# Raw-Bass two-layer GNN kernel: on-chip segment search, packed edge rows, tiled edge softmax with carry across tiles, mean aggregation and layer norms

A Trainium2 kernel in raw Bass, reviewed for correctness before it was run.

## The reference

~~~python
import numpy as np
import jax
import jax.numpy as jnp
def _softmax(x, axis=-1):
    return jax.nn.softmax(x, axis=axis)
def _gelu(x):
    return jax.nn.gelu(x, approximate=True)
def _silu(x):
    return jax.nn.silu(x)
def _sigmoid(x):
    return jax.nn.sigmoid(x)
def _layernorm(x, axis=-1, eps=1e-05):
    m = jnp.mean(x, axis=axis, keepdims=True)
    v = jnp.var(x, axis=axis, keepdims=True)
    return (x - m) / jnp.sqrt(v + eps)
def _scatter_add(tgt, idx, src, axis=0):
    return tgt.at[idx].add(src)
def _segment_sum(src, seg, n):
    return jax.ops.segment_sum(src, seg, n)
kernel_name = 'mk_gnn_resnorm_d2_gnn_r16_fe69d6'
def setup_inputs(seed: int=0):
    np.random.seed(seed)
    _w = jnp.asarray
    def _rec_inputs():
        import jax
        import jax.numpy as jnp
        _gk = jax.random.key(seed)
        x = -0.0004402 + 1 * jax.random.normal(jax.random.fold_in(_gk, 1), (6250, 16), jnp.float32)
        src = jax.random.randint(jax.random.fold_in(_gk, 2), (200000,), 0, 6250, jnp.int32)
        dst = jax.random.randint(jax.random.fold_in(_gk, 3), (200000,), 0, 6250, jnp.int32)
        _o = jnp.argsort(dst, stable=True)
        src = src[_o]
        dst = dst[_o]
        edge_attr_16 = -3.57403e-05 + 0.999761 * jax.random.normal(jax.random.fold_in(_gk, 12), (200000, 16), jnp.float32)
        return (x, src, dst, edge_attr_16)
    x, src, dst, edge_attr_16 = _rec_inputs()
    def _L0_gnn_setup():
        import jax, jax.numpy as jnp
        import numpy as np
        N_NODES = 1875
        N_EDGES = 18750
        IN_FEATS = 16
        OUT_FEATS = 16
        EDGE_DIM = 16
        key = jax.random.key(seed)
        ks = jax.random.split(key, 8)
        feat = jax.random.normal(ks[0], (N_NODES, IN_FEATS), dtype=jnp.float32)
        efeat = jax.random.normal(ks[1], (N_EDGES, EDGE_DIM), dtype=jnp.float32)
        W_msg = jax.random.normal(ks[2], (EDGE_DIM, IN_FEATS * OUT_FEATS), dtype=jnp.float32) * 0.1
        b_msg = jnp.zeros((IN_FEATS * OUT_FEATS,), dtype=jnp.float32)
        W_attn = jax.random.normal(ks[3], (EDGE_DIM, IN_FEATS * OUT_FEATS), dtype=jnp.float32) * 0.1
        b_attn = jnp.zeros((IN_FEATS * OUT_FEATS,), dtype=jnp.float32)
        src = jax.random.randint(ks[4], (N_EDGES,), 0, N_NODES, dtype=jnp.int32)
        dst = jax.random.randint(ks[5], (N_EDGES,), 0, N_NODES, dtype=jnp.int32)
        return {'feat': feat, 'efeat': efeat, 'W_msg': W_msg, 'b_msg': b_msg, 'W_attn': W_attn, 'b_attn': b_attn, 'src': src, 'dst': dst}
    _L0_gnn_all = _L0_gnn_setup()
    _L0_gnn_in = {k: v for k, v in _L0_gnn_all.items() if k in ('W_msg', 'b_msg', 'W_attn', 'b_attn')}
    del _L0_gnn_all
    def _L1_gnn_setup():
        import jax, jax.numpy as jnp
        import numpy as np
        N_NODES = 6250
        N_EDGES = 200000
        D_FEAT = 16
        key = jax.random.key(seed)
        k1, k2, k3 = jax.random.split(key, 3)
        x = jax.random.normal(k1, (N_NODES, D_FEAT), dtype=jnp.float32)
        edge_index = jax.random.randint(k2, (2, N_EDGES), 0, N_NODES, dtype=jnp.int64)
        edge_attr = jax.random.normal(k3, (N_EDGES, D_FEAT), dtype=jnp.float32)
        return {'x': x, 'edge_index': edge_index, 'edge_attr': edge_attr}
    _L1_gnn_all = _L1_gnn_setup()
    _L1_gnn_in = {k: v for k, v in _L1_gnn_all.items() if k in ()}
    del _L1_gnn_all
    return {'x': x, 'src': src, 'dst': dst, 'edge_attr_16': edge_attr_16, 'L0_gnn_W_msg': _L0_gnn_in['W_msg'], 'L0_gnn_b_msg': _L0_gnn_in['b_msg'], 'L0_gnn_W_attn': _L0_gnn_in['W_attn'], 'L0_gnn_b_attn': _L0_gnn_in['b_attn']}
def reference(x, src, dst, edge_attr_16, L0_gnn_W_msg, L0_gnn_b_msg, L0_gnn_W_attn, L0_gnn_b_attn):
    import jax
    import jax.numpy as jnp
    def _L0_gnn_ref(feat, efeat, W_msg, b_msg, W_attn, b_attn, src, dst):
        import jax, jax.numpy as jnp
        import numpy as np
        N_NODES = 1875
        N_EDGES = 18750
        IN_FEATS = 16
        OUT_FEATS = 16
        EDGE_DIM = 16
        N, in_f = feat.shape
        E = efeat.shape[0]
        w_m = (efeat @ W_msg + b_msg).reshape(E, in_f, -1)
        w_a = (efeat @ W_attn + b_attn).reshape(E, in_f, -1)
        h_src = feat[src][:, :, None]
        e1 = w_m * h_src
        e2 = w_a * h_src
        seg_max = jax.ops.segment_max(e2, dst, num_segments=N)
        ex = jnp.exp(e2 - seg_max[dst])
        denom = jax.ops.segment_sum(ex, dst, num_segments=N)
        attn = ex / denom[dst]
        ft = jax.ops.segment_sum(e1 * attn, dst, num_segments=N)
        return ft.sum(axis=1)
    def _L1_gnn_ref(x, edge_index, edge_attr):
        import jax, jax.numpy as jnp
        import numpy as np
        N_NODES = 6250
        N_EDGES = 200000
        D_FEAT = 16
        nb_node = x.shape[0]
        dst = edge_index[1]
        sums = jax.ops.segment_sum(edge_attr, dst, num_segments=nb_node)
        counts = jax.ops.segment_sum(jnp.ones((edge_attr.shape[0],), dtype=edge_attr.dtype), dst, num_segments=nb_node)
        denom = jnp.where(counts > 0, counts, jnp.ones_like(counts))
        return sums / denom[:, None]
    edge_index = jnp.stack([src, dst])
    x = _layernorm(x + _L0_gnn_ref(x, edge_attr_16, L0_gnn_W_msg, L0_gnn_b_msg, L0_gnn_W_attn, L0_gnn_b_attn, src, dst), axis=-1)
    x = _layernorm(x + _L1_gnn_ref(x, edge_index, edge_attr_16), axis=-1)
    return x
_drawn_inputs = setup_inputs
def setup_inputs(seed=0):
    import zlib
    import numpy as np
    out = dict(_drawn_inputs(seed))
    spreads = {'L0_gnn_b_msg': (0.0, 0.1), 'L0_gnn_b_attn': (0.0, 0.1)}
    factors = {}
    for name, (base, spread) in spreads.items():
        noise = np.random.default_rng([zlib.crc32(name.encode()), seed]).standard_normal(out[name].shape)
        drawn = base * np.exp(spread * noise) if base else spread * noise
        out[name] = jnp.asarray(drawn.astype(out[name].dtype))
    for name, factor in factors.items():
        out[name] = (out[name] * factor).astype(out[name].dtype)
    return out
~~~

## The kernel

A first version; none has passed the check yet.

The kernel finds each node's edge range by a two-level count over the sorted `dst`, then packs every node's edges into rows of eight slots. Each 128-row tile gathers edge records and source features and builds the edge weights with one K=100 bf16 matmul over a three-way split. It takes a segmented running max by scans on transposed data, then sums exponentials and messages per node with an equality-matrix matmul. A node that spans tiles is carried through `SEL`, a rescale factor and the `DNS` ring, and only its last row is scattered to `DTD`. A final pass divides, adds the residuals, averages edge attributes by degree and applies both layer norms.

~~~python
import concourse.bass as bass
from concourse import mybir
from contextlib import ExitStack
N = 6250
E = 200000
L = 8
NC = 49
NP = 128 * NC
EB = 512
NB = 391
EC = 1563
EP = 128 * EC
NT = 239
RC = 240
NR = 128 * RC
RW = 41
DW = 528
K = 100
BIG = -1.0e35
NONE = 100000.0
PADS = -1.0e30
def gnn_kernel(nc, xt, dst, src, ea, wc, cst, out):
    f32, bf16, i32 = mybir.dt.float32, mybir.dt.bfloat16, mybir.dt.int32
    ALU, ACT, AX = mybir.AluOpType, mybir.ActivationFunctionType, mybir.AxisListType
    RECD = nc.dram_tensor("rec_d", [EP, RW], i32, kind="Internal").ap()
    RTD = nc.dram_tensor("rt_d", [NR, 4], f32, kind="Internal").ap()
    NIDD = nc.dram_tensor("nid_d", [NR + 2], f32, kind="Internal").ap()
    E0D = nc.dram_tensor("e0_d", [NR], f32, kind="Internal").ap()
    CND = nc.dram_tensor("cn_d", [NR], f32, kind="Internal").ap()
    MKD = nc.dram_tensor("mk_d", [RC, 384], f32, kind="Internal").ap()
    DTD = nc.dram_tensor("dt_d", [NP, DW], f32, kind="Internal").ap()
    ctx = ExitStack()
    with ctx:
        def sb(name, shape, dt=f32):
            return ctx.enter_context(nc.sbuf_tensor(name, shape, dt))
        def sem(name):
            return ctx.enter_context(nc.semaphore(name))
        CS = sb("CS", [128, 692])
        IDN, TRI, E127 = CS[:, 0:128], CS[:, 128:256], CS[:, 256:257]
        NVAL, RID, IO8 = CS[:, 257:307], CS[:, 307:547], CS[:, 547:555]
        SENT, ONE = CS[0:1, 555:557], CS[0:1, 557:685]
        IDB = sb("IDB", [128, 128], bf16)
        FI = sb("FI", [1, NB], i32)
        FF = sb("FF", [1, NB])
        FB = sb("FB", [128, NB])
        JK = sb("JK", [128, 512])
        BC = sb("BC", [128, 50])
        QF = sb("QF", [128, 50])
        QI = sb("QI", [128, 50], i32)
        EM = sb("EM", [128, 3, L * 512])
        BL = EM[:, 1, 0:4 * EB].bitcast(i32).rearrange("p (b e) -> p b e", b=4)
        BF = EM[:, 1, 4 * EB:8 * EB].rearrange("p (b e) -> p b e", b=4)
        CB = sb("CB", [128, 50])
        SS = sb("SS", [128, 50])
        DG = sb("DG", [128, NC])
        T1 = sb("T1", [128, NC])
        TI = sb("TI", [128, NC], i32)
        TJ = sb("TJ", [128, NC], i32)
        NRW = sb("NRW", [128, NC])
        INC = sb("INC", [128, NC])
        OFF = sb("OFF", [128, 1])
        NV = sb("NV", [128, NC, 4])
        SI = sb("SI", [128, NC], i32)
        ZR = sb("ZR", [128, RC])
        M1 = EM[:, 2, 0:960]
        RT = EM[:, 2, 960:1920].rearrange("p (c w) -> p c w", w=4)
        F4 = EM[:, 2, 1920:2880].rearrange("p (w c) -> p w c", w=4)
        F5 = EM[:, 2, 2880:3840].rearrange("p (w c) -> p w c", w=4)
        CX = sb("CX", [4, 132])
        CT = sb("CT", [4, 128])
        CY = sb("CY", [128, 4])
        R1 = sb("R1", [128, RC])
        R2 = sb("R2", [128, RC])
        R3 = sb("R3", [128, RC])
        RE = sb("RE", [128, RC])
        RCN = sb("RCN", [128, RC])
        RN = sb("RN", [128, RC])
        TN = sb("TN", [120, 2, 130])
        TE = sb("TE", [120, 2, 128])
        TC = sb("TC", [120, 2, 128])
        TS = sb("TS", [120, 2, 128])
        MKT = sb("MKT", [120, 2, 384])
        NID = sb("NID", [128, RC])
        E0 = sb("E0", [128, RC], i32)
        CNT = sb("CNT", [128, RC])
        SX = sb("SX", [128, RC], i32)
        INV = EM[:, 0, 2176:4096].rearrange("p (c j) -> p c j", j=L)
        VAL = sb("VAL", [128, RC, L])
        INI = sb("INI", [128, RC, L], i32)
        FLG = sb("FLG", [128, RC, L], bf16)
        DI = sb("DI", [128, DW])
        WF = sb("WF", [17, 512])
        WH = sb("WH", [17, 3, 512], bf16)
        WD = sb("WD", [17, 512])
        FLW = sb("FLW", [1, 512], bf16)
        WS = sb("WS", [K, 512], bf16)
        CH = 66
        chunks = [(o, min(CH, EC - o)) for o in range(0, EC, CH)]
        XI = EM[:, 0, 0:2 * CH * 16].rearrange("p (b c k) -> p b c k", b=2, k=16)
        SR = sb("SR", [128, EC], i32)
        XD = EM[:, 0, 2 * CH * 16:3 * CH * 16].rearrange("p (c k) -> p c k", k=16)
        RB = sb("RB", [128, 2, CH, RW], i32)
        REC = sb("REC", [128, 3, L * RW], i32)
        IX = sb("IX", [128, 3, L], i32)
        H = sb("H", [128, 3, L * 16])
        XP = sb("XP", [128, 2, L, K], bf16)
        LT = sb("LT", [K, 2, L * 128], bf16)
        MX = sb("MX", [128, 256])
        MF = sb("MF", [128, 256])
        MT = sb("MT", [128, 2, 256])
        MK = sb("MK", [128, 3, 384])
        U = sb("U", [128, 3, 128])
        SEL = sb("SEL", [128, 3, 128])
        DL = sb("DL", [128, 2])
        DR = sb("DR", [128, 2])
        AL = sb("AL", [128, 2])
        DNS = sb("DNS", [128, 4, DW])
        DSC = sb("DSC", [128, 512])
        EV = sb("EV", [128, L, 16])
        EA = sb("EA", [128, 4, 16])
        EB2 = sb("EB2", [128, 2, 16])
        ES = sb("ES", [128, 2, 16])
        DTT = EM[:, 0, 0:4 * DW].rearrange("p (b w) -> p b w", w=DW)
        RCP = sb("RCP", [128, 256])
        PRD = sb("PRD", [128, 256])
        FT = sb("FT", [128, NC, 16])
        SA = sb("SA", [128, NC, 16])
        XN = sb("XN", [128, NC, 16])
        Y = sb("Y", [128, NC, 16])
        Y2 = sb("Y2", [128, NC, 16])
        ST = sb("ST", [128, 4, NC])
        RCN2 = sb("RCN2", [128, NC])
        PW = ctx.enter_context(nc.psum_tensor("PW", [128, 4, 512], f32))
        PTB = ctx.enter_context(nc.psum_tensor("PTB", [128, L * 128], bf16))
        PMB = ctx.enter_context(nc.psum_tensor("PMB", [128, 512], f32))
        PDN = ctx.enter_context(nc.psum_tensor("PDN", [128, 512], f32))
        PAL = ctx.enter_context(nc.psum_tensor("PAL", [128, 512], f32))
        names = """d_cs d_f d_w d_w2 d_sr d_i0 d_i1 d_i2 d_rt d_sc0 d_rl d_s1 d_tl d_mkd d_out d_xn
            v_id v_p v_pc v_q v_blk v_rr v_tr v_rb v_w v_x1 v_x3
            v_mult v_rmax v_u v_scan v_del v_sev v_gm v_cm v_sub v_e v_z
            p_f p_o p_x p_y p_t p_T p_W p_mT p_S p_MB p_al p_sum
            a_w a_blk a_x0 a_x2 a_xp a_T a_exp a_rel a_al a_dn a_z a_sa
            g_m g_idx g_ev""".split()
        S = {n: sem(n) for n in names}
        d_xi = [sem(f"d_xi{i}") for i in range(2)]
        d_ro = [sem(f"d_ro{i}") for i in range(2)]
        d_bl = [sem(f"d_bl{i}") for i in range(4)]
        d_rec = [sem(f"d_rec{i}") for i in range(3)]
        d_h = [sem(f"d_h{i}") for i in range(3)]
        d_mk = [sem(f"d_mk{i}") for i in range(3)]
        d_st = [sem(f"d_st{i}") for i in range(4)]
        d_dt = [sem(f"d_dt{i}") for i in range(4)]
        nq = len(chunks)
        block = ctx.enter_context(nc.Block())
        @block.sync
        def _(sp):
            sp.dma_start(CS[:, :], cst).then_inc(S["d_cs"], 16)
            sp.dma_start(FI[:, :], dst.rearrange("(b e) -> e b", e=EB)[0:1, :],
                         allow_slow_non_contiguous=True).then_inc(S["d_f"], 16)
            sp.dma_start(WF[:, :], wc).then_inc(S["d_w"], 16)
            sp.dma_start(SR[:, :], src.rearrange("(p c) -> p c", c=EC)).then_inc(S["d_sr"], 16)
            eav = ea.rearrange("(p c) k -> p c k", c=EC)
            recv = RECD.rearrange("(p c) w -> p c w", c=EC)
            def load(q):
                o, n = chunks[q]
                if q >= 2:
                    sp.wait_ge(S["a_x0"], 4 * (q - 2) + 4)
                    sp.wait_ge(S["v_x1"], q - 1)
                sp.dma_start(XI[:, q % 2, 0:n, :], eav[:, o:o + n, :]).then_inc(d_xi[q % 2], 16)
            load(0)
            load(1)
            for q, (o, n) in enumerate(chunks):
                sp.wait_ge(S["a_x0"], 4 * q + 4)
                sp.wait_ge(S["v_x3"], q + 1)
                sp.dma_start(recv[:, o:o + n, :], RB[:, q % 2, 0:n, :]).then_inc(d_ro[q % 2], 16)
                if q == 0:
                    sp.wait_ge(S["a_w"], 2)
                    sp.wait_ge(S["v_w"], 2)
                    sp.wait_ge(S["g_m"], 5)
                    for k, part in enumerate((0, 0, 0, 1, 1, 2)):
                        sp.dma_start(WS[16 * k:16 * k + 16, :], WH[0:16, part, :]).then_inc(S["d_w2"], 16)
                    for k in range(3):
                        sp.dma_start(WS[96 + k:97 + k, :], WH[16:17, k, :]).then_inc(S["d_w2"], 16)
                    sp.dma_start(WS[99:100, :], FLW[:, :]).then_inc(S["d_w2"], 16)
                    sp.wait_ge(S["g_m"], 8)
                    sp.dma_start(RTD.rearrange("(p c) w -> p (c w)", c=RC), M1[:, :]).then_inc(S["d_i0"], 16)
                    for c in range(NC):
                        sp.dma_start(DTD[128 * c:128 * c + 128, :], DI[:, :]).then_inc(S["d_i1"], 16)
                if q + 2 < nq:
                    load(q + 2)
            sp.wait_ge(S["d_sc0"], 16 * NC)
            sp.dma_start(RT[:, :, :], RTD.rearrange("(p c) w -> p c w", c=RC)).then_inc(S["d_rl"], 16)
            sp.wait_ge(S["v_rr"], 3)
            sp.dma_start(E0D.rearrange("(p c) -> p c", c=RC), RE[:, :]).then_inc(S["d_s1"], 16)
            sp.dma_start(CND.rearrange("(p c) -> p c", c=RC), RCN[:, :]).then_inc(S["d_s1"], 16)
            sp.dma_start(NIDD[1:NR + 1].rearrange("(p c) -> p c", c=RC), RN[:, :]).then_inc(S["d_s1"], 16)
            sp.dma_start(NIDD[0:1].unsqueeze(0), SENT[:, 0:1]).then_inc(S["d_s1"], 16)
            sp.dma_start(NIDD[NR + 1:NR + 2].unsqueeze(0), SENT[:, 1:2]).then_inc(S["d_s1"], 16)
            sp.wait_ge(S["d_s1"], 80)
            v0 = NIDD[0:NR].rearrange("(h t r) -> t h r", h=2, r=128)
            v1 = NIDD[2:NR + 2].rearrange("(h t r) -> t h r", h=2, r=128)
            sp.dma_start(TN[:, :, 0:128], v0).then_inc(S["d_tl"], 16)
            sp.dma_start(TN[:, :, 128:130], v1[:, :, 126:128]).then_inc(S["d_tl"], 16)
            sp.dma_start(TE[:, :, :], E0D.rearrange("(h t r) -> t h r", h=2, r=128)).then_inc(S["d_tl"], 16)
            sp.dma_start(TC[:, :, :], CND.rearrange("(h t r) -> t h r", h=2, r=128)).then_inc(S["d_tl"], 16)
            sp.wait_ge(S["v_tr"], 6)
            sp.dma_start(MKD.rearrange("(h t) r -> t h r", h=2), MKT[:, :, :]).then_inc(S["d_mkd"], 16)
            sp.wait_ge(S["d_mkd"], 16)
            sp.dma_start(XN[:, :, :], xt[0:NP, :].rearrange("(p c) k -> p c k", c=NC)).then_inc(S["d_xn"], 16)
            for t in range(NT):
                if t >= 3:
                    sp.wait_ge(S["v_scan"], 4 * (t - 3) + 4)
                    sp.wait_ge(S["v_u"], 2 * (t - 3) + 2)
                sp.dma_start(MK[:, t % 3, :], MKD[t:t + 1, :].broadcast_to([128, 384])).then_inc(d_mk[t % 3], 16)
            for b in range(4):
                sp.wait_ge(d_st[b], 16 * len(range(b, NT, 4)))
            dtv = DTD.rearrange("(p c) w -> p c w", c=NC)
            for c in range(NC):
                if c >= 4:
                    sp.wait_ge(S["v_e"], 3 * (c - 4) + 2)
                    sp.wait_ge(S["a_sa"], c - 3)
                sp.dma_start(DTT[:, c % 4, :], dtv[:, c, :]).then_inc(d_dt[c % 4], 16)
            sp.wait_ge(S["v_z"], 99)
            sp.dma_start(out[0:127 * NC, :].rearrange("(p c) k -> p c k", c=NC), Y2[0:127, :, :]).then_inc(S["d_out"], 16)
            sp.dma_start(out[127 * NC:N, :].unsqueeze(0), Y2[127:128, 0:N - 127 * NC, :]).then_inc(S["d_out"], 16)
            sp.wait_ge(S["d_out"], 32)
        @block.gpsimd
        def _(g):
            g.memset(FLW[:, :], 0.0).then_inc(S["g_m"], 1)
            g.wait_ge(S["g_m"], 1)
            flv = FLW[:, :].rearrange("p (i a o) -> p i a o", a=2, o=16)
            g.memset(M1[:, :], -1.0).then_inc(S["g_m"], 1)
            g.memset(DI[:, :], 0.0).then_inc(S["g_m"], 1)
            g.wait_ge(S["g_m"], 3)
            div = DI[:, 0:512].rearrange("p (i a o) -> p i a o", a=2, o=16)
            g.memset(div[:, :, 0, :], 1.0).then_inc(S["g_m"], 1)
            g.memset(flv[:, :, 0, :], PADS).then_inc(S["g_m"], 1)
            g.memset(ZR[:, :], 0.0).then_inc(S["g_m"], 1)
            g.memset(XP[:, :, :, 96:99], 1.0).then_inc(S["g_m"], 1)
            g.memset(CX[:, 0:1], -1.0).then_inc(S["g_m"], 1)
            dv = dst.rearrange("(b e) -> b e", e=EB)
            for c in range(50):
                g.wait_ge(S["v_q"], c // 10 + 1)
                if c >= 4:
                    g.wait_ge(S["a_blk"], c - 3)
                g.indirect_dma_start(BL[:, c % 4, :], None, dv,
                                     bass.IndirectOffsetOnAxis(ap=QI[:, c:c + 1], axis=0)).then_inc(d_bl[c % 4], 16)
            g.wait_ge(S["v_pc"], 1)
            g.wait_ge(S["d_i0"], 16)
            for c in range(NC):
                g.indirect_dma_start(RTD, bass.IndirectOffsetOnAxis(ap=SI[:, c:c + 1], axis=0), NV[:, c, :], None,
                                     bounds_check=NR - 1, oob_is_err=False).then_inc(S["d_sc0"], 16)
            g.wait_ge(S["v_rb"], 3)
            for b in range(2):
                g.wait_ge(d_ro[b], 16 * len(range(b, nq, 2)))
            g.wait_ge(S["d_i1"], 16 * NC)
            def rows(t):
                if t >= 3:
                    g.wait_ge(S["a_xp"], 4 * (t - 3) + 4)
                g.indirect_dma_start(REC[:, t % 3, :], None, RECD,
                                     bass.IndirectOffsetOnAxis(ap=E0[:, t:t + 1], axis=0)).then_inc(d_rec[t % 3], 16)
            def sums(t):
                g.wait_ge(S["a_dn"], t + 1)
                g.wait_ge(S["v_sev"], t + 1)
                g.indirect_dma_start(DTD, bass.IndirectOffsetOnAxis(ap=SX[:, t:t + 1], axis=0), DNS[:, t % 4, :], None,
                                     bounds_check=N - 1, oob_is_err=False).then_inc(d_st[t % 4], 16)
            rows(0)
            for t in range(NT):
                b = t % 3
                if t >= 2:
                    g.wait_ge(S["g_idx"], t - 1)
                    g.wait_ge(S["g_ev"], 4 * (t - 2) + 4)
                if t + 1 < NT:
                    rows(t + 1)
                g.wait_ge(d_rec[b], 16 * (t // 3 + 1))
                rec = REC[:, b, :].rearrange("p (j w) -> p j w", w=RW)
                if t >= 3:
                    for k in (b,):
                        g.wait_ge(d_h[k], 128 * (t // 3))
                g.tensor_tensor(IX[:, b, :].unsqueeze(2), rec[:, :, 40:41], INI[:, t, :].unsqueeze(2), ALU.add)\
                    .then_inc(S["g_idx"], 1)
                g.wait_ge(S["g_idx"], t + 1)
                if t >= 3:
                    g.wait_ge(S["v_mult"], 4 * (t - 3) + 4)
                for j in range(L):
                    g.indirect_dma_start(H[:, b, 16 * j:16 * j + 16], None, xt,
                                         bass.IndirectOffsetOnAxis(ap=IX[:, b, j:j + 1], axis=0)).then_inc(d_h[b], 16)
                n = 4 * t
                if t >= 2:
                    g.wait_ge(S["p_S"], t - 1)
                g.tensor_tensor(EV[:, :, :], rec[:, :, 0:16].bitcast(f32), VAL[:, t, :].unsqueeze(2).broadcast_to([128, L, 16]),
                                ALU.mult).then_inc(S["g_ev"], 1)
                g.wait_ge(S["g_ev"], n + 1)
                g.tensor_tensor(EA[:, :, :], EV[:, 0:4, :], EV[:, 4:8, :], ALU.add).then_inc(S["g_ev"], 1)
                g.wait_ge(S["g_ev"], n + 2)
                g.tensor_tensor(EB2[:, :, :], EA[:, 0:2, :], EA[:, 2:4, :], ALU.add).then_inc(S["g_ev"], 1)
                g.wait_ge(S["g_ev"], n + 3)
                g.tensor_tensor(ES[:, t % 2, :], EB2[:, 0, :], EB2[:, 1, :], ALU.add).then_inc(S["g_ev"], 1)
                if t >= 3:
                    sums(t - 3)
            for t in range(NT - 3, NT):
                sums(t)
            for b in range(4):
                g.wait_ge(d_st[b], 16 * len(range(b, NT, 4)))
        @block.scalar
        def _(a):
            a.wait_ge(S["d_w"], 16)
            a.activation(WH[:, 0, :], WF[:, :], ACT.Copy).then_inc(S["a_w"], 1)
            a.wait_ge(S["v_w"], 1)
            a.activation(WH[:, 1, :], WD[:, :], ACT.Copy).then_inc(S["a_w"], 1)
            def blk(c):
                a.wait_ge(d_bl[c % 4], 16 * (c // 4 + 1))
                if c >= 4:
                    a.wait_ge(S["v_blk"], c - 3)
                a.activation(BF[:, c % 4, :], BL[:, c % 4, :], ACT.Copy).then_inc(S["a_blk"], 1)
            a.wait_ge(S["d_sr"], 16)
            c = 0
            for q, (o, n) in enumerate(chunks):
                b = q % 2
                a.wait_ge(d_xi[b], 16 * (q // 2 + 1))
                if q >= 2:
                    a.wait_ge(d_ro[b], 16 * (q // 2))
                a.activation(RB[:, b, 0:n, 16:24].bitcast(bf16), XI[:, b, 0:n, :], ACT.Copy).then_inc(S["a_x0"], 1)
                a.activation(RB[:, b, 0:n, 0:16].bitcast(f32), XI[:, b, 0:n, :], ACT.Copy).then_inc(S["a_x0"], 1)
                a.copy(RB[:, b, 0:n, 40:41], SR[:, o:o + n].unsqueeze(2)).then_inc(S["a_x0"], 1)
                a.wait_ge(S["v_x1"], q + 1)
                a.activation(RB[:, b, 0:n, 24:32].bitcast(bf16), XD[:, 0:n, :], ACT.Copy).then_inc(S["a_x0"], 1)
                for _ in range(3):
                    if c < 50:
                        blk(c)
                        c += 1
            for c in range(c, 50):
                blk(c)
            def expand(t):
                a.wait_ge(d_rec[t % 3], 16 * (t // 3 + 1))
                if t >= 2:
                    a.wait_ge(S["p_T"], t - 1)
                rec = REC[:, t % 3, :].rearrange("p (j w) -> p j w", w=RW)
                x = XP[:, t % 2, :, :]
                a.activation(x[:, :, 0:48], rec[:, :, 16:40].bitcast(bf16), ACT.Copy).then_inc(S["a_xp"], 1)
                a.activation(x[:, :, 48:80], rec[:, :, 16:32].bitcast(bf16), ACT.Copy).then_inc(S["a_xp"], 1)
                a.activation(x[:, :, 80:96], rec[:, :, 16:24].bitcast(bf16), ACT.Copy).then_inc(S["a_xp"], 1)
                a.activation(x[:, :, 99:100], FLG[:, t, :].unsqueeze(2), ACT.Copy).then_inc(S["a_xp"], 1)
            def evac(t):
                a.wait_ge(S["p_T"], t + 1)
                if t >= 2:
                    a.wait_ge(S["p_W"], 4 * (t - 2) + 4)
                a.activation(LT[:, t % 2, :], PTB[0:K, :], ACT.Copy).then_inc(S["a_T"], 1)
            a.wait_ge(S["v_rb"], 3)
            a.wait_ge(S["g_m"], 8)
            expand(0)
            evac(0)
            expand(1)
            for t in range(NT + 1):
                if t + 1 < NT:
                    evac(t + 1)
                if t + 2 < NT:
                    expand(t + 2)
                if 1 <= t < NT:
                    a.wait_ge(S["v_del"], t)
                    a.activation(DR[:, :], DL[:, :], ACT.Relu, scale=-1.0).then_inc(S["a_rel"], 1)
                    a.wait_ge(S["a_rel"], t)
                    if t >= 2:
                        a.wait_ge(S["p_al"], t - 1)
                    a.activation(AL[:, :], DR[:, :], ACT.Exp, scale=-1.0).then_inc(S["a_al"], 1)
                if t < NT:
                    e = EM[:, t % 3, :].rearrange("p (x a o) -> p x a o", a=2, o=16)
                    a.wait_ge(S["v_sub"], t + 1)
                    for h in range(2):
                        v = e[:, 64 * h:64 * h + 64, 0, :]
                        a.activation(v, v, ACT.Exp).then_inc(S["a_exp"], 1)
                if t >= 1:
                    u = t - 1
                    a.wait_ge(S["p_sum"], u + 1)
                    if u >= 4:
                        a.wait_ge(d_st[u % 4], 16 * (u // 4))
                    a.activation(DNS[:, u % 4, 0:512], PDN[:, :], ACT.Copy).then_inc(S["a_dn"], 1)
            for c in range(NC):
                a.wait_ge(d_dt[c % 4], 16 * (c // 4 + 1))
                a.activation(SA[:, c, :], DTT[:, c % 4, 512:528], ACT.Copy).then_inc(S["a_sa"], 1)
            for k in range(2):
                a.wait_ge(S["v_z"], 6 + 20 * k)
                a.activation(ST[:, 2, :], ST[:, 1, :], ACT.Sqrt).then_inc(S["a_z"], 1)
        @block.tensor
        def _(pe):
            pe.wait_ge(S["d_cs"], 16)
            pe.wait_ge(S["v_p"], 1)
            pe.matmul(PMB[:, 0:NB], ONE, FF[:, :], start=True, stop=True).then_inc(S["p_f"], 1)
            pe.wait_ge(S["v_p"], 3)
            pe.matmul(PMB[:, 0:1], TRI, INC[:, NC - 1:NC], start=True, stop=True).then_inc(S["p_o"], 1)
            pe.wait_ge(S["v_p"], 4)
            pe.transpose(PMB[0:4, 0:128], F4[:, :, RC - 1], IDN).then_inc(S["p_x"], 1)
            pe.wait_ge(S["v_p"], 5)
            pe.transpose(PMB[:, 0:4], CX[:, 0:128], CS[0:4, 0:4]).then_inc(S["p_y"], 1)
            pe.wait_ge(S["v_tr"], 7)
            for h in range(2):
                for k, a in enumerate((TN[:, :, 1:129], TE, TC, TS)):
                    b = (PMB, PDN)[h]
                    pe.transpose(b[:, 128 * k:128 * k + 120], a[:, h, :], CS[0:120, 0:120]).then_inc(S["p_t"], 1)
            pe.wait_ge(S["d_w2"], 160)
            pe.wait_ge(S["v_id"], 1)
            def T(t):
                pe.wait_ge(S["a_xp"], 4 * t + 4)
                if t >= 1:
                    pe.wait_ge(S["a_T"], t)
                for j in range(L):
                    i = pe.transpose(PTB[0:K, 128 * j:128 * j + 128], XP[:, t % 2, j, :], IDB[:, :])
                i.then_inc(S["p_T"], 1)
            def W(t, k):
                if k == 0:
                    pe.wait_ge(S["a_T"], t + 1)
                m = 4 * t + k
                if m >= 2:
                    pe.wait_ge(S["v_mult"], m - 1)
                for j in (2 * k, 2 * k + 1):
                    i = pe.matmul(PW[:, j % 4, :], LT[:, t % 2, 128 * j:128 * j + 128], WS[:, :], start=True, stop=True)
                i.then_inc(S["p_W"], 1)
            def gsum(t, *slots):
                for j in slots:
                    if j == 0:
                        pe.wait_ge(S["v_gm"], 2 * t + 1)
                        if t >= 1:
                            pe.wait_ge(S["a_dn"], t)
                    if j == 4:
                        pe.wait_ge(S["v_gm"], 2 * t + 2)
                    last = t == 0 and j == L - 1
                    i = pe.matmul(PDN[:, :], U[:, t % 3, :], EM[:, t % 3, 512 * j:512 * j + 512], start=(j == 0), stop=last)
                    if last:
                        i.then_inc(S["p_sum"], 1)
            def carry(t):
                if t >= 1:
                    pe.wait_ge(S["v_cm"], t)
                    pe.matmul(PDN[:, :], SEL[:, t % 3, :], DSC[:, :], start=False, stop=True).then_inc(S["p_sum"], 1)
            pe.wait_ge(S["v_tr"], 15)
            T(0)
            W(0, 0)
            W(0, 1)
            for t in range(NT + 1):
                if t >= 2:
                    gsum(t - 2, 3, 4)
                if t < NT:
                    W(t, 2)
                if t >= 2:
                    gsum(t - 2, 5)
                if t < NT:
                    W(t, 3)
                if t >= 2:
                    gsum(t - 2, 6, 7)
                    carry(t - 2)
                if t + 1 < NT:
                    T(t + 1)
                if t < NT:
                    pe.wait_ge(S["v_rmax"], t + 1)
                    pe.transpose(PMB[:, 0:128], MX[:, 0:128], IDN)
                    pe.transpose(PMB[:, 128:256], MX[:, 128:256], IDN).then_inc(S["p_mT"], 1)
                    pe.wait_ge(S["g_ev"], 4 * t + 4)
                    pe.wait_ge(S["v_u"], 2 * t + 2)
                    i = pe.matmul(PAL[:, 256:272], U[:, t % 3, :], ES[:, t % 2, :], start=True, stop=(t == 0))
                    if t >= 1:
                        pe.wait_ge(S["v_sev"], t)
                        i = pe.matmul(PAL[:, 256:272], SEL[:, t % 3, :], DNS[:, (t - 1) % 4, 512:528], start=False, stop=True)
                    i.then_inc(S["p_S"], 1)
                if t >= 1:
                    gsum(t - 1, 0)
                if t < NT:
                    pe.wait_ge(S["v_scan"], 4 * t + 4)
                    pe.transpose(PMB[:, 256:384], MT[:, t % 2, 0:128], IDN)
                    pe.transpose(PMB[:, 384:512], MT[:, t % 2, 128:256], IDN).then_inc(S["p_MB"], 1)
                if t >= 1:
                    gsum(t - 1, 1, 2)
                if 1 <= t < NT:
                    pe.wait_ge(S["a_al"], t)
                    pe.wait_ge(S["v_sev"], t + 1)
                    if t >= 2:
                        pe.wait_ge(S["v_cm"], t - 1)
                    for h in range(2):
                        i = pe.transpose(PAL[:, 128 * h:128 * h + 128], AL[:, h:h + 1].broadcast_to([128, 128]), IDN)
                    i.then_inc(S["p_al"], 1)
                if t + 1 < NT:
                    W(t + 1, 0)
                    W(t + 1, 1)
            gsum(NT - 1, 3, 4, 5, 6, 7)
            carry(NT - 1)
        @block.vector
        def _(v):
            chain = [0]
            s_c = S["v_q"]
            lk = ctx.enter_context(nc.semaphore("v_link"))
            def link(i):
                chain[0] += 1
                i.then_inc(lk, 1)
                v.wait_ge(lk, chain[0])
            v.wait_ge(S["d_cs"], 16)
            v.tensor_copy(IDB[:, :], IDN).then_inc(S["v_id"], 1)
            v.wait_ge(S["d_f"], 16)
            v.tensor_copy(FF[:, :], FI[:, :]).then_inc(S["v_p"], 1)
            v.wait_ge(S["a_w"], 1)
            v.tensor_tensor(WD[:, :], WF[:, :], WH[:, 0, :], ALU.subtract).then_inc(S["v_w"], 1)
            v.wait_ge(S["a_w"], 2)
            v.tensor_tensor(WH[:, 2, :], WD[:, :], WH[:, 1, :], ALU.subtract).then_inc(S["v_w"], 1)
            def x_diff(q):
                o, n = chunks[q]
                b = q % 2
                v.wait_ge(S["a_x0"], 4 * q + 1)
                v.tensor_tensor(XD[:, 0:n, :], XI[:, b, 0:n, :], RB[:, b, 0:n, 16:24].bitcast(bf16), ALU.subtract).then_inc(S["v_x1"], 1)
                v.wait_ge(S["a_x0"], 4 * q + 4)
                v.tensor_tensor(RB[:, b, 0:n, 32:40].bitcast(bf16), XD[:, 0:n, :], RB[:, b, 0:n, 24:32].bitcast(bf16), ALU.subtract).then_inc(S["v_x3"], 1)
                v.wait_ge(S["v_x3"], q + 1)
            v.wait_ge(S["p_f"], 1)
            link(v.tensor_copy(FB[:, :], PMB[:, 0:NB]))
            for g5 in range(5):
                for c in range(10 * g5, 10 * g5 + 10):
                    i = v.tensor_scalar(JK[:, 0:NB], FB[:, :], NVAL[:, c:c + 1], None, ALU.is_lt, ALU.add,
                                        accum_out=BC[:, c:c + 1])
                    link(i)
                s = slice(10 * g5, 10 * g5 + 10)
                link(v.tensor_scalar(QF[:, s], BC[:, s], 1.0, 0.0, ALU.subtract, ALU.max))
                v.tensor_copy(QI[:, s], QF[:, s]).then_inc(S["v_q"], 1)
            c = 0
            def blk(c):
                v.wait_ge(S["a_blk"], c + 1)
                v.tensor_scalar(JK[:, :], BF[:, c % 4, :], NVAL[:, c:c + 1], None, ALU.is_lt, ALU.add,
                                accum_out=CB[:, c:c + 1]).then_inc(S["v_blk"], 1)
                v.wait_ge(S["v_blk"], c + 1)
            for q in range(nq):
                x_diff(q)
                for _ in range(3):
                    if c < 50:
                        blk(c)
                        c += 1
            for c in range(c, 50):
                blk(c)
            link(v.scalar_tensor_tensor(SS[:, :], QF[:, :], float(EB), CB[:, :], ALU.mult, ALU.add))
            link(v.tensor_tensor(DG[:, :], SS[:, 1:50], SS[:, 0:49], ALU.subtract))
            link(v.tensor_scalar(T1[:, :], DG[:, :], 7.0, None, ALU.add))
            link(v.tensor_copy(TI[:, :], T1[:, :]))
            link(v.tensor_scalar(TJ[:, :], TI[:, :], 3, None, ALU.logical_shift_right))
            link(v.tensor_copy(NRW[:, :], TJ[:, :]))
            v.wait_ge(S["g_m"], 8)
            i = v.tensor_tensor_scan(INC[:, :], NRW[:, :], ZR[:, 0:NC], 0.0, ALU.add, ALU.add)
            i.then_inc(S["v_p"], 2)
            v.wait_ge(S["v_p"], 3)
            link(v.tensor_tensor(T1[:, :], INC[:, :], NRW[:, :], ALU.subtract))
            v.wait_ge(S["p_o"], 1)
            link(v.tensor_copy(OFF[:, :], PMB[:, 0:1]))
            link(v.tensor_scalar(NV[:, :, 3], T1[:, :], OFF[:, 0:1], None, ALU.add))
            link(v.tensor_copy(NV[:, :, 0], NVAL[:, 0:NC]))
            link(v.tensor_copy(NV[:, :, 1], SS[:, 0:49]))
            link(v.tensor_copy(NV[:, :, 2], SS[:, 1:50]))
            link(v.tensor_scalar(T1[:, :], NRW[:, :], 0.0, NONE, ALU.is_equal, ALU.mult))
            v.tensor_tensor(SI[:, :], T1[:, :], NV[:, :, 3], ALU.add).then_inc(S["v_pc"], 1)
            v.wait_ge(S["d_rl"], 16)
            for f in range(4):
                i = v.tensor_tensor_scan(F4[:, f, :], RT[:, :, f], RT[:, :, f], -1.0, ALU.max, ALU.max)
                link(i)
            v.tensor_copy(CY[:, :], F4[:, :, RC - 1]).then_inc(S["v_p"], 1)
            v.wait_ge(S["p_x"], 1)
            link(v.tensor_copy(CT[:, :], PMB[0:4, 0:128]))
            v.tensor_tensor_scan(CX[:, 1:129], CT[:, :], CT[:, :], -1.0, ALU.max, ALU.max).then_inc(S["v_p"], 1)
            v.wait_ge(S["p_y"], 1)
            link(v.tensor_copy(CY[:, :], PMB[:, 0:4]))
            link(v.tensor_tensor(F5[:, :, :], F4[:, :, :], CY[:, :].unsqueeze(2).broadcast_to([128, 4, RC]), ALU.max))
            link(v.tensor_tensor(R1[:, :], RID, F5[:, 3, :], ALU.subtract))
            link(v.scalar_tensor_tensor(R2[:, :], R1[:, :], float(L), F5[:, 1, :], ALU.mult, ALU.add))
            link(v.tensor_tensor(R3[:, :], R2[:, :], F5[:, 2, :], ALU.is_ge))
            link(v.tensor_tensor(R1[:, :], F5[:, 2, :], R2[:, :], ALU.subtract))
            v.tensor_scalar(RCN[:, :], R1[:, :], float(L), 0.0, ALU.min, ALU.max).then_inc(S["v_rr"], 1)
            v.wait_ge(S["v_rr"], 1)
            link(v.scalar_tensor_tensor(R1[:, :], R3[:, :], -1.0, R2[:, :], ALU.mult, ALU.mult))
            v.tensor_tensor(RE[:, :], R2[:, :], R1[:, :], ALU.add).then_inc(S["v_rr"], 1)
            v.scalar_tensor_tensor(RN[:, :], R3[:, :], float(N), F5[:, 0, :], ALU.mult, ALU.max).then_inc(S["v_rr"], 1)
            v.wait_ge(S["d_tl"], 64)
            mk = MKT[:, :, :].rearrange("t h (k r) -> t h k r", k=3)
            v.tensor_copy(mk[:, :, 0, :], TN[:, :, 1:129]).then_inc(S["v_tr"], 1)
            v.tensor_tensor(mk[:, :, 1, :], TN[:, :, 1:129], TN[:, :, 0:128], ALU.not_equal).then_inc(S["v_tr"], 1)
            v.tensor_tensor(mk[:, :, 2, :], TN[:, :, 1:129], TN[:, :, 2:130], ALU.not_equal).then_inc(S["v_tr"], 1)
            v.wait_ge(S["v_tr"], 3)
            link(v.tensor_scalar(TS[:, :, :], mk[:, :, 2, :], -NONE, NONE, ALU.mult, ALU.add))
            v.wait_ge(S["v_tr"], 3)
            v.tensor_scalar(mk[:, :, 1, :], mk[:, :, 1, :], BIG, None, ALU.mult).then_inc(S["v_tr"], 1)
            v.tensor_scalar(mk[:, :, 2, :], mk[:, :, 2, :], BIG, None, ALU.mult).then_inc(S["v_tr"], 1)
            v.tensor_tensor(TS[:, :, :], TS[:, :, :], TN[:, :, 1:129], ALU.add).then_inc(S["v_tr"], 1)
            v.wait_ge(S["v_tr"], 6)
            link(v.tensor_copy(TS[:, :, 0:1], TS[:, :, 0:1]))
            v.tensor_copy(CT[:, 0:1], CT[:, 0:1]).then_inc(S["v_tr"], 1)
            for h in range(2):
                v.wait_ge(S["p_t"], 4 * h + 4)
                b = (PMB, PDN)[h]
                for k, a in enumerate((NID, E0, CNT, SX)):
                    v.tensor_copy(a[:, 120 * h:120 * h + 120], b[:, 128 * k:128 * k + 120]).then_inc(S["v_tr"], 1)
            v.wait_ge(S["v_tr"], 15)
            link(v.tensor_tensor(INV[:, :, :], IO8.unsqueeze(1).broadcast_to([128, RC, L]),
                                 CNT[:, :].unsqueeze(2).broadcast_to([128, RC, L]), ALU.is_ge))
            return_marks = [
                v.tensor_scalar(VAL[:, :, :], INV[:, :, :], -1.0, 1.0, ALU.mult, ALU.add),
                v.tensor_scalar(INI[:, :, :], INV[:, :, :], float(N), None, ALU.mult),
                v.tensor_copy(FLG[:, :, :], INV[:, :, :]),
            ]
            for i in return_marks:
                i.then_inc(S["v_rb"], 1)
            for t in range(NT + 1):
                b, e = t % 3, t % 2
                if t < NT:
                    v.wait_ge(d_mk[b], 16 * (t // 3 + 1))
                    if t >= 3:
                        v.wait_ge(S["p_sum"], t - 2)
                    v.tensor_scalar(U[:, b, :], MK[:, b, 0:128], NID[:, t:t + 1], None, ALU.is_equal).then_inc(S["v_u"], 1)
                    v.tensor_scalar(SEL[:, b, :], MK[:, b, 0:128], NID[:, max(t - 1, 0):max(t - 1, 0) + 1], E127,
                                    ALU.is_equal, ALU.mult).then_inc(S["v_u"], 1)
                    v.wait_ge(d_h[b], 128 * (t // 3 + 1))
                    for k in range(4):
                        v.wait_ge(S["p_W"], 4 * t + k + 1)
                        w = PW[:, 2 * (k % 2):2 * (k % 2) + 2, :].rearrange("p j (i c) -> p (j i) c", c=32)
                        hb = H[:, b, 32 * k:32 * k + 32].unsqueeze(2).broadcast_to([128, 32, 32])
                        v.tensor_tensor(EM[:, b, 1024 * k:1024 * k + 1024].rearrange("p (x c) -> p x c", c=32), w, hb,
                                        ALU.mult).then_inc(S["v_mult"], 1)
                    v.wait_ge(S["v_mult"], 4 * t + 4)
                    if t >= 1:
                        v.wait_ge(S["p_mT"], t)
                    em = EM[:, b, :].rearrange("p (j i a o) -> p i a o j", j=L, a=2, o=16)
                    v.tensor_reduce(MX[:, :].rearrange("p (i o) -> p i o", o=16), em[:, :, 0, :, :], AX.X, ALU.max)\
                        .then_inc(S["v_rmax"], 1)
                def gm(u, h):
                    v.wait_ge(S["a_exp"], 2 * u + h + 1)
                    x = EM[:, u % 3, 2048 * h:2048 * h + 2048].rearrange("p (x a o) -> p x a o", a=2, o=16)
                    v.tensor_tensor(x[:, :, 1, :], x[:, :, 1, :], x[:, :, 0, :], ALU.mult).then_inc(S["v_gm"], 1)
                if t >= 1:
                    gm(t - 1, 0)
                if t < NT:
                    v.wait_ge(S["p_mT"], t + 1)
                    for h in range(2):
                        s = slice(128 * h, 128 * h + 128)
                        init = BIG if t == 0 else MT[:, 1 - e, 128 * h + 127:128 * h + 128]
                        v.tensor_tensor_scan(MF[:, s], MK[:, b, 128:256], PMB[:, s], init, ALU.add, ALU.max)\
                            .then_inc(S["v_scan"], 1)
                    for h in range(2):
                        s = slice(128 * h, 128 * h + 128)
                        v.wait_ge(S["v_scan"], 4 * t + h + 1)
                        v.tensor_tensor_scan(MT[:, e, s][:, ::-1], MK[:, b, 256:384][:, ::-1], MF[:, s][:, ::-1], BIG,
                                             ALU.add, ALU.max).then_inc(S["v_scan"], 1)
                    v.wait_ge(S["v_scan"], 4 * t + 4)
                    if t >= 1:
                        if t >= 2:
                            v.wait_ge(S["a_rel"], t - 1)
                        m0 = MT[:, 1 - e, :].rearrange("p (h r) -> p h r", r=128)[:, :, 127]
                        m1 = MT[:, e, :].rearrange("p (h r) -> p h r", r=128)[:, :, 0]
                        v.tensor_tensor(DL[:, :], m0, m1, ALU.subtract).then_inc(S["v_del"], 1)
                    v.wait_ge(S["p_S"], t + 1)
                    if t >= 4:
                        v.wait_ge(d_st[t % 4], 16 * (t // 4))
                    v.tensor_copy(DNS[:, t % 4, 512:528], PAL[:, 256:272]).then_inc(S["v_sev"], 1)
                if t >= 1:
                    gm(t - 1, 1)
                if t >= 2:
                    u = t - 1
                    v.wait_ge(S["a_dn"], u)
                    v.wait_ge(S["p_al"], u)
                    if u >= 2:
                        v.wait_ge(S["p_sum"], u)
                    dn = DNS[:, (u - 1) % 4, 0:512].rearrange("p (i a o) -> p i a o", a=2, o=16)
                    al = PAL[:, 0:256].rearrange("p (i o) -> p i o", o=16).unsqueeze(2).broadcast_to([128, 16, 2, 16])
                    v.tensor_tensor(DSC[:, :].rearrange("p (i a o) -> p i a o", a=2, o=16), dn, al, ALU.mult)\
                        .then_inc(S["v_cm"], 1)
                if t < NT:
                    v.wait_ge(S["p_MB"], t + 1)
                    x = EM[:, b, :].rearrange("p (j i a o) -> p j i a o", j=L, a=2, o=16)
                    mb = PMB[:, 256:512].rearrange("p (i o) -> p i o", o=16)
                    for i in range(1):
                        xx = x[:, :, :, 0, :]
                        v.tensor_tensor(xx, xx, mb.unsqueeze(1).broadcast_to([128, L, 16, 16]), ALU.subtract)\
                            .then_inc(S["v_sub"], 1)
            for c in range(NC):
                v.wait_ge(d_dt[c % 4], 16 * (c // 4 + 1))
                d = DTT[:, c % 4, 0:512].rearrange("p (i a o) -> p i a o", a=2, o=16)
                v.reciprocal(RCP[:, :].rearrange("p (i o) -> p i o", o=16), d[:, :, 0, :]).then_inc(S["v_e"], 1)
                v.wait_ge(S["v_e"], 3 * c + 1)
                v.tensor_tensor(PRD[:, :].rearrange("p (i o) -> p i o", o=16), d[:, :, 1, :],
                                RCP[:, :].rearrange("p (i o) -> p i o", o=16), ALU.mult).then_inc(S["v_e"], 1)
                v.wait_ge(S["v_e"], 3 * c + 2)
                v.tensor_reduce(FT[:, c, :], PRD[:, :].rearrange("p (i o) -> p o i", o=16), AX.X, ALU.add)\
                    .then_inc(S["v_e"], 1)
            v.wait_ge(S["v_e"], 3 * NC)
            v.wait_ge(S["a_sa"], NC)
            v.wait_ge(S["d_xn"], 16)
            zc = [0]
            def z(i):
                zc[0] += 1
                i.then_inc(S["v_z"], 1)
                v.wait_ge(S["v_z"], zc[0])
            def bc(a):
                return a.unsqueeze(2).broadcast_to([128, NC, 16])
            def upto(n):
                while zc[0] < n:
                    z(v.memset(T1[:, 0:1], 0.0))
            def layernorm(k):
                base = 20 * k
                assert zc[0] == base + 1
                z(v.tensor_reduce(ST[:, 0, :], Y[:, :, :], AX.X, ALU.add))
                z(v.tensor_scalar(ST[:, 0, :], ST[:, 0, :], 1.0 / 16, None, ALU.mult))
                z(v.tensor_tensor(Y[:, :, :], Y[:, :, :], bc(ST[:, 0, :]), ALU.subtract))
                z(v.tensor_tensor(Y2[:, :, :], Y[:, :, :], Y[:, :, :], ALU.mult))
                v.tensor_reduce(ST[:, 3, :], Y2[:, :, :], AX.X, ALU.add).then_inc(lk, 1)
                chain[0] += 1
                v.wait_ge(lk, chain[0])
                v.tensor_scalar(ST[:, 1, :], ST[:, 3, :], 1.0 / 16, 1.0e-5, ALU.mult, ALU.add).then_inc(S["v_z"], 1)
                zc[0] += 1
                v.wait_ge(S["a_z"], k + 1)
                z(v.reciprocal(ST[:, 0, :], ST[:, 2, :]))
                z(v.tensor_tensor(Y2[:, :, :], Y[:, :, :], bc(ST[:, 0, :]), ALU.mult))
            z(v.tensor_tensor(Y[:, :, :], XN[:, :, :], FT[:, :, :], ALU.add))
            layernorm(0)
            z(v.tensor_scalar(T1[:, :], DG[:, :], 1.0, None, ALU.max))
            z(v.reciprocal(RCN2[:, :], T1[:, :]))
            z(v.tensor_tensor(SA[:, :, :], SA[:, :, :], bc(RCN2[:, :]), ALU.mult))
            z(v.tensor_tensor(XN[:, :, :], SA[:, :, :], Y2[:, :, :], ALU.add))
            upto(20)
            z(v.tensor_copy(Y[:, :, :], XN[:, :, :]))
            layernorm(1)
            upto(99)
def kernel(**inputs):
    import numpy as np
    import concourse.bacc as bacc
    from concourse.bass_utils import run_bass_kernel_spmd as run
    x, ea = np.asarray(inputs["x"]), np.asarray(inputs["edge_attr_16"])
    src, dst = np.asarray(inputs["src"]), np.asarray(inputs["dst"])
    xt = np.concatenate([x, np.ones((N, 16), x.dtype)])
    eap = np.concatenate([ea, np.zeros((EP - E, 16), ea.dtype)])
    srcp = np.concatenate([src, np.zeros(EP - E, src.dtype)])
    dstp = np.concatenate([dst, np.full(NB * EB - E, 1 << 20, dst.dtype)])
    wa, wm = (np.asarray(inputs[f"L0_gnn_W_{k}"]).reshape(16, 16, 1, 16) for k in ("attn", "msg"))
    ba, bm = (np.asarray(inputs[f"L0_gnn_b_{k}"]).reshape(1, 16, 1, 16) for k in ("attn", "msg"))
    wc = np.concatenate([np.concatenate([wa, wm], 2), np.concatenate([ba, bm], 2)], 0).reshape(17, 512)
    cst = np.zeros((128, 692), np.float32)
    p = np.arange(128)
    cst[:, 0:128] = np.eye(128)
    cst[:, 128:256] = p[:, None] < p[None, :]
    cst[127, 256] = 1
    cst[:, 257:307] = p[:, None] * NC + np.arange(50)
    cst[:, 307:547] = p[:, None] * RC + np.arange(RC)
    cst[:, 547:555] = np.arange(8)
    cst[0, 555:557] = -1, -2
    cst[0, 557:685] = 1
    nc = bacc.Bacc("TRN2", target_bir_lowering=False, num_devices=1)
    arrays, args = {}, []
    for name, a in (("xt", xt), ("dst", dstp), ("src", srcp), ("ea", eap), ("wc", wc), ("cst", cst)):
        a = np.ascontiguousarray(a)
        arrays[f"in_{name}"] = a
        args.append(nc.dram_tensor(f"in_{name}", a.shape, mybir.dt.from_np(a.dtype), kind="ExternalInput").ap())
    o = nc.dram_tensor("out_0", (N, 16), mybir.dt.float32, kind="ExternalOutput").ap()
    gnn_kernel(nc, *args, o)
    r = run(nc, [arrays], core_ids=[0])
    return r.results[0]["out_0"]
~~~

## The check

The check is the build for the chip, then a run in the instruction-level simulator with its race detector on. The run must end, and the outputs must be finite and agree with the reference within bounds. The ways it can end:

A. it passes
B. a data race: two accesses to the same memory (SBUF, PSUM or DRAM) that nothing orders, a PSUM bank conflict among them
C. a semaphore race: a wait that different increments can meet, or an increment or clear that is not ordered with a wait and can change what the wait sees
D. deadlock or hang: instructions wait on each other for ever, whether the build finds the cycle, the simulator stops, or the run times out
E. NaN or inf turns up in an output or on the way
F. wrong values: finite, but they differ from the reference by more than the check allows
G. a read of memory that was never written or still holds another tile's data, or an access out of bounds
H. the build refuses the kernel: no space, an operand or instruction that the hardware rules do not allow, or a check of the builder such as low-precision accumulation
I. the chip stops the program with an error

## The review, before the run

**Space.** The SBUF tensors sum to about 194,200 bytes per partition, under the roughly 208 KiB usable. PSUM is exactly eight banks: `PW` four, `PTB`, `PMB`, `PDN` and `PAL` one each. About 91 semaphores are used.

**Rows and indices.** Rows are at most (200000 + 7·6250)/8 = 30,468, and `NT`·128 = 30,592. Record gathers read 8·41 words from row `E0`; the last reaches at most row index 200,006 of 200,064 rows, and all rows are written. Invalid slots index `xt` rows 6250 to 12,499, which exist and hold ones. `SX` passes the bound 6249 only on a node's last row; pad rows carry 6250.

**EM overlays.** `BL`/`BF` (slot 1), `M1`/`RT`/`F4`/`F5` (slot 2) and `XI`/`XD`/`INV` (slot 0) are dead before `v_mult` writes them. For `INV`, the first multiply waits `p_W`, which follows `a_xp`, which follows `v_rb` 3. `DTT` reuses slot 0 after all `d_st` totals, hence after every `a_dn` and `p_sum`.

**Main-loop buffers.**
- `EM`, `U`, `SEL`: `v.wait_ge(S["p_sum"], t - 2)` proves tile t-3's carry is done.
- `REC`: `rows(t+1)` waits `a_xp`, `g_idx` and `g_ev` for tile t-2, the slot's last user.
- `IX`, `H`: guarded by `d_h` (8·16 = 128 per tile) and `v_mult`.
- `DNS`: both writers wait `d_st` for t-4; the older `cm` read is covered through `v_cm` and `p_sum`.
- `DSC`: `cm(u)` waits `p_sum >= u`, so carry u-1 is done.
- `XP`, `LT`, `ES`, `DL`, `MT` and `MK` are each guarded or ordered transitively. `DR` has no direct wait; `Exp(t-1)` precedes `T(t+1)` through `a_al`.

**PSUM banks.** `PW` alternates bank pairs with `v_mult >= m-1`. `PMB` is rewritten for MX only after `v_rmax`, which follows the previous subtract on Vector. In `PAL`, the first matmul of `S(t)` is issued before `pe.wait_ge(S["v_sev"], t)`. For t ≥ 2 the previous `al(t-1)` already waited that value. For t = 1 `v_rmax` 2 covers it, by Vector's in-order completion. `S(t)` starts a group while `PAL[:, 0:256]` still holds unread alphas. The Trainium skill's PSUM page says `first_mm` clears bits and leaves unwritten data readable, so `cm` still reads them. `PDN` stays open over two trips, but nothing else in the main loop writes that bank.

**Deadlock.** Traced trip t:
- PE needs `evac(t)` and `gm(t-2,1)` from earlier trips.
- Scalar's `expand(t+2)` needs g trip t+1, whose predecessor needs `a_dn >= t-2`, among other waits.
- Vector's `cm(t-1)` needs `carry(t-2)`, which precedes `T(t+1)` on PE.

No cycle appears, and the tail counts match: `p_al` NT-1, `p_sum` NT. For `v_z`, Scalar waits 6 and 26, the asserts hold at 1 and 21, and the end is 99.

**Semaphores.** Shared DMA semaphores are waited only at full totals: `d_w2` 160, `d_s1` 80, `d_tl` 64, `d_sc0` 784. So are `d_i1` at 784 and `d_out` at 32; the others used are per slot or carry a single DMA.

**Numerics.** Six bf16 product terms give near-fp32 weights. Masked scores are about -1e30; minus a real max, exp gives 0. Pad rows subtract to 0 and stay finite. `BIG` sums reach -2e35, inside fp32. Empty nodes read denominator 1 and numerator 0 from `DI`. Alpha is clamped by Relu, so unrelated tiles cannot overflow.

**Operand rules.** `tensor_tensor` patterns need at most three free dimensions. No Vector instruction takes two PSUM tensors, and operands start at partition 0. bf16 reaches PSUM only through transposes.

**Least trust.** The record gather has a 328-word destination row over a 41-word source row, `REC[:, t % 3, :]` from `RECD`. It relies on the builder taking the length from the destination. Next are the unsynchronised indirect scatters to `RTD` and `DTD`: their rows are disjoint, but a detector that treats the whole tensor as written would object. Reversed slices `[:, ::-1]` and the +2 increment on `v_p` also rest on the builder.

A 0.58, B 0.10, C 0.03, D 0.05, E 0.02, F 0.06, G 0.03, H 0.12, I 0.01

Forecast: A.

## The result

The version passed the check.

## Why

The check passed and no other run is shown, so the orderings below come from the code. None of the slips named was run.

**`PAL`, one bank with two users.** `S(t)` writes columns 256:272 and `al(t)` writes columns 0:256. Vector reads both ranges.
- `al(t)` waits `pe.wait_ge(S["v_sev"], t + 1)` and `v_cm >= t - 1`. Both earlier reads are therefore done before PE touches the bank.
- `S(t)` for t ≥ 2 inherits that wait, because `al(t-1)` comes before it on PE. For t = 1 `v_rmax >= 2` covers it, which Vector raises after the copy that raised `v_sev`.
- `S(t)` starts a group while the alphas of t-1 are unread. The Trainium skill's page on PSUM says a starting matmul clears bits, not data, so `cm` still finds them.
- Without the `v_sev` wait, PE could write the bank during Vector's copy at t = 1. For t ≥ 2 the `v_cm` wait also covers that copy, because `cm(t-1)` follows it on Vector.

**`PDN`, open over two trips.** `gsum(t, 0)` starts the group and `carry(t)` stops it for t ≥ 1; for tile 0, which has no carry, the slot 7 matmul stops it. `pe.wait_ge(S["a_dn"], t)` keeps the start behind Scalar's copy of the previous tile. In the main loop no other instruction writes that bank.

**Rings of three and four.**
- From t = 3, `EM`, `U` and `SEL` are written for tile t only after `v.wait_ge(S["p_sum"], t - 2)`, which counts tile t-3's last matmul.
- `DNS` has two writers, and each waits `d_st[t % 4]` at `16 * (t // 4)`. At most one scatter per semaphore is then in flight.
- `H` takes eight gathers, so Vector waits `128 * (t // 3 + 1)`. A wait of 16 per tile would let it read slots that had not landed.

**`DR`, which has no wait of its own.** `Relu(t)` may not overwrite `DR` while `Exp(t-1)` reads it. `a.wait_ge(S["v_del"], t)` covers every trip: `DL(t)` follows `p_mT >= t + 1`, and the MX transposes of trip t follow `al(t-1)` on PE, which waited `a_al >= t - 1`.

**Masking.** A pad slot gets `PADS` through the flag column, and the weight is then multiplied by the source feature. `INI` moves the index by `N`, to rows that `np.ones((N, 16), x.dtype)` fills, so the product stays near -1e30. Zeros there would make the score 0 and add a spurious term to the denominator. A negative feature would turn the mask positive.

**Sums across tiles.** The forward scan starts from the last column of the previous `MT`, and `BIG` cuts it at a new node. `SEL` is nonzero only on partition 127 and matching ids. `scale=-1.0` into Relu and again into Exp gives alpha = exp(-max(m1 - m0, 0)), never above 1.

**Indices.** At most 30,468 rows fit in 239·128 = 30,592. A valid row starts at edge 199,999 at the latest, so record reads reach at most row index 200,006 of 200,064 rows. Rows that are not a node's last get an id of 1e5 or more, and pad rows, whose own id is 6250, get at least that. Both exceed `bounds_check=N - 1` and are skipped.

**Not settled.** The result gives no error margin. It does not show which waits are needed and which are redundant. It also does not say whether the race detector compares the rows of the `RTD` and `DTD` scatters or lets them pass for another reason.

## On a chip

No run on a chip is shown. Two reuses, `PMB` after the subtract and `PAL` at t = 1, rest on a later Vector increment such as `v_rmax` proving an earlier Vector read complete by program order, and the Trainium skill's page on PSUM says a real collision raises an error and mostly gives its readers wrong data. Exp and Sqrt on the chip come from activation tables with their own error (the skill's ScalarE page).

## The review in hindsight

The forecast was right. The deciding step was following each shared bank and ring to a specific wait with trip numbers. For `PAL` it separated t ≥ 2 from t = 1 and settled the unread alphas by the rule that a starting matmul leaves data in place. The worries it listed last, namely the 328-word gather destination, the scatters, the reversed slices and the +2 increment, were all accepted by the check.

One closure was incomplete. For `DR` the review wrote "`Exp(t-1)` precedes `T(t+1)` through `a_al`". That chain reaches Scalar only through `evac(t + 1)`, which is guarded by `if t + 1 < NT` and so is absent at t = NT-1. The conclusion still holds, because `v_del` carries the same order on every trip.

The masking line was also short. "Masked scores are about -1e30" holds because the rows used by invalid slots are ones and not zeros. The review noted the ones under indices but did not connect the two.

`INV` at columns 2176:4096 lies over part of `XD` at 2112:3168. The review called the overlays dead before `v_mult`, but that pair needs its own argument. It is `x_diff`'s waits on `a_x0 >= 4 * q + 4` and `v_x3 >= q + 1`, with Vector's order.

## What to carry to other kernels

When a buffer has no wait of its own, follow the chain that orders it through every trip. A chain that passes through a conditional stage such as `if t + 1 < NT` must be checked again on the last trip.
Where two groups share a PSUM bank, check separately which instruction clears bits, which overwrites data and which reads are pending. The skill's PSUM page says a starting matmul clears bits over the whole bank in the quadrants it writes but leaves unwritten data alone.
If a mask is added before a multiplication, check the factor in the masked positions: its sign and size must leave the product as large and negative as the mask needs.
